# A change to a kernel

A Trainium2 kernel in raw Bass. Each change is traced through the code before it is run; then its result is given, and at the end why.

## The inputs

The reference program's inputs, by name, type and shape:

~~~text
L0_attn_x: float32 [32, 256, 128]
L0_attn_w_qkv: float32 [384, 128]
L0_attn_b_qkv: float32 [384]
L0_attn_w1_write: float32 [64, 128]
L0_attn_w2_write: float32 [64, 128]
L0_attn_w1_read: float32 [64, 128]
L0_attn_w2_read: float32 [64, 128]
L0_attn_w_out: float32 [128, 128]
L0_attn_b_out: float32 [128]
L0_attn_decay_logits: float32 [16]
L0_attn_bias_scale: float32 [16]
L0_ffn_Wg: float32 [128, 8]
L0_ffn_W1: float32 [8, 128, 256]
L0_ffn_W2: float32 [8, 128, 256]
L0_ffn_W3: float32 [8, 256, 128]
L0_c: float32 [32, 128]
L0_wmod: float32 [128, 768]
~~~

## The kernel

This version passes the check below. Parts that the changes do not touch are left out, as marked.

~~~python
import concourse.bass as bass
from concourse import mybir
from contextlib import ExitStack
fp32 = mybir.dt.float32
f32r = mybir.dt.float32r
bf16 = mybir.dt.bfloat16
i32 = mybir.dt.int32
u32 = mybir.dt.uint32
ALU = mybir.AluOpType
ACT = mybir.ActivationFunctionType
AX = mybir.AxisListType
P = 128
NB, T, D = 32, 256, 128
H, DH, PD = 16, 8, 4
NT = T // P
E, HF = 8, 256
NS, NM, NR = 6, 14, 6
COMP_K = ((0, 3, 0), (3, 2, 1), (5, 1, 2))
COMP_Q = ((0, 3, 0), (3, 2, 0), (5, 1, 0))
# ... lines 20 to 26 stand in the diff
RAW0 = NS * NM
TOP = NS * NV
SCALE = float(DH) ** -0.5
EPS = 1e-5
MASK = -1e30
class Signal:
    def __init__(self, sem, per):
        self.sem, self.per = sem, per
def wait(eng, signal, batch, k=None):
    value = batch * signal.per + (signal.per if k is None else k)
    if not isinstance(value, int) or value > 0:
        eng.wait_ge(signal.sem, value)
def settle(eng, settled):
    eng.sem_inc(settled, 1)
JOBS = [
# ... lines 42 to 50 left out
BANK = {name: bank for _, name, _, bank in JOBS}
def span(start, count):
    return slice(start, start + count) if isinstance(start, int) else bass.ds(start, count)
def one(batch):
    return span(batch, 1)
def live(batch):
    return not isinstance(batch, int) or 0 <= batch < NB
def before(n, b):
    bank, m = JOBS[n][3], n
    while True:
# ... lines 61 to 65 left out
        if isinstance(b, int) and b < -5:
            return None
def iterations(engine, body):
    for b in range(-4, 4):
        body(b, b % 2)
    with engine.Fori(2, NB // 2 - 2) as i:
        body(i * 2, 0)
        body(i * 2 + 1, 1)
# ... lines 74 to 77 left out
def build(nc, x, w_qkv, b_qkv, w1_write, w2_write, w1_read, w2_read, w_out, b_out,
          decay_logits, bias_scale, Wg, W1, W2, W3, c, wmod, out):
    with ExitStack() as whole:
# ... lines 81 to 83 left out
        def sem(name):
            held.append(nc.alloc_semaphore(name=name))
            return held[-1]
        def release(mark):
            with nc.Block() as block:
                @block.gpsimd
                def _(pool):
                    nc.clear_and_free_semaphores(held[mark:])
            del held[mark:]
        def signal(name, per=1):
            return Signal(sem(name), per)
        x_all = sb(whole, "x_all", [P, NB * NT * D])
# ... lines 96 to 99 left out
        pads = sb(whole, "pads", [P, 16, ROW])
        xg = nc.dram_tensor("xg", (XROWS, ROW), fp32).ap()
        yab = nc.dram_tensor("yab", (YROWS, D), fp32).ap()
        kq_rows = [nc.dram_tensor(f"kq_rows{n}", (2, TOP, H, T), bf16).ap() for n in range(2)]
# ... lines 104 to 122 left out
        ids = a("ids", [P, NB, NT, 2], i32)
# ... lines 124 to 132 left out
def setup(nc, stack, sem, sb, v):
    x, mod, ident = v["x"], v["mod"], v["ident"]
    w_proj, decay = v["w_proj"], v["decay"]
    with stack:
# ... lines 137 to 147 left out
        silu_c = s("silu_c", [P, NB])
        dist_i = s("dist_i", [P, P], i32); dist = s("dist", [P, P])
        steps_i = s("steps_i", [P, 2, P], i32); line_log = s("line_log", [6 * H, 1])
        e_i = s("e_i", [P, E], i32); eb_i = s("eb_i", [P, E], i32); ec_i = s("ec_i", [P, E], i32); no_i = s("no_i", [1, TILES], i32)
        tri0 = s("tri0", [P, P]); tri1 = s("tri1", [P, P])
        mask0 = s("mask0", [P, P]); mask1 = s("mask1", [P, P])
        ga_abs = s("ga_abs", [P, 2, NB]); ga_sign = s("ga_sign", [P, 2, NB]); ga_two = s("ga_two", [P, 2, NB])
# ... lines 155 to 165 left out
        with nc.Block() as block:
            @block.sync
            def _(sp):
                sp.dma_start(wq_raw[:], v["w_qkv"].rearrange("(m p) d -> p m d", p=P)).then_inc(ld_w, 16)
                for n, w in enumerate(("w1_write", "w1_read", "w2_write", "w2_read")):
                    sp.dma_start(wl_raw[:, n, :], v[w]).then_inc(ld_w, 16)
                sp.dma_start(wo_raw[:], v["w_out"]).then_inc(ld_w, 16)
                for n in range(8):
                    k = NB * NT // 8
                    sp.dma_start(v["x_all"][:, n * k * D:(n + 1) * k * D].rearrange("p (n d) -> p n d", d=D), xd[:, n * k:(n + 1) * k, :]).then_inc(ld_x, 16)
                sp.wait_ge(ld_x, 128)
            @block.gpsimd
            def _(pool):
# ... lines 179 to 184 left out
                nc.gpsimd.affine_select(out=ident[:], in_=ident[:], compare_op=ALU.not_equal, fill=1.0, base=0,
                                        pattern=[[-1, P]], channel_multiplier=1).then_inc(ident_ok, 1)
                step(nc.gpsimd.iota(dist_i[:], pattern=[[1, P]], base=0, channel_multiplier=-1))
                nc.gpsimd.tensor_scalar(dist[:], dist_i[:], 0.0, None, ALU.max)
                step(nc.gpsimd.iota(steps_i[:, 0, :], pattern=[[-1, P]], base=P, channel_multiplier=0))
                step(nc.gpsimd.iota(steps_i[:, 1, :], pattern=[[1, P]], base=0, channel_multiplier=0))
                nc.gpsimd.tensor_copy(v["line_decay"][:], steps_i[0:6 * H]).then_inc(cols_ok, 1)
                step(nc.gpsimd.iota(e_i[:], pattern=[[1, E]], base=0, channel_multiplier=0))
                nc.gpsimd.tensor_copy(v["iota8"][:], e_i[:])
# ... lines 194 to 200 stand in the diff
                step(nc.gpsimd.iota(ec_i[:], pattern=[[CAP, E]], base=0, channel_multiplier=1))
                nc.gpsimd.tensor_copy(v["ebase"][:], eb_i[:])
                nc.gpsimd.tensor_copy(v["ecol"][:], ec_i[:])
                nc.gpsimd.tensor_copy(v["tile_no"][:], no_i[:])
                step(nc.gpsimd.affine_select(out=tri1[:], in_=tri0[:], compare_op=ALU.is_gt, fill=0.0, base=0,
                                             pattern=[[1, P]], channel_multiplier=-1))
                nc.gpsimd.tensor_copy(v["trib"][:], tri1[:])
                step(nc.gpsimd.memset(v["pads"][:], 0.0))
                step(nc.gpsimd.iota(v["pads"][:, :, D:D + 1].bitcast(i32), pattern=[[P, 16], [0, 1]], base=2 * NB * T,
                                    channel_multiplier=1))
                step(nc.gpsimd.memset(mask0[:], 0.0))
                step(nc.gpsimd.affine_select(out=mask1[:], in_=mask0[:], compare_op=ALU.is_ge, fill=MASK, base=0,
                                             pattern=[[-1, P]], channel_multiplier=1))
# ... lines 214 to 217 left out
                for n in range(2):
                    for kq, half in ((0, 1), (1, 0)):
                        main = v["kq_rows"][n][kq, 0:RAW0].rearrange("(s r) h t -> r h s t", s=NS)[DH:NM]
                        pool.dma_start(main.rearrange("r h s t -> (r h) s t")[:, :, half * P:half * P + P],
                                       zero_rows[0:6 * H].unsqueeze(1).broadcast_to([6 * H, NS, P])).then_inc(v["zeros_stored"], 16)
                pool.wait_ge(exp_ok, 1)
                nc.gpsimd.affine_select(out=decay[:], in_=decay[:], compare_op=ALU.is_gt, fill=0.0, base=0,
                                        pattern=[[0, H], [1, P]], channel_multiplier=-1).then_inc(setup_done, 1)
                pool.wait_ge(setup_done, 1)
            @block.tensor
            def _(pe):
                pe.wait_ge(ident_ok, 1)
                pe.wait_ge(ld_c, 16 * 2)
                nc.tensor.transpose(tC[:, 256:256 + NB], c_raw[:], ident[0:NB, 0:NB]).then_inc(cT_ok, 1)
# ... lines 232 to 256 left out
            def _(act):
                act.dma_start(c_raw[:], v["c"]).then_inc(ld_c, 16)
                act.dma_start(wmod_sb[:], v["wmod"]).then_inc(ld_c, 16)
                act.dma_start(logit[:], v["decay_logits"].rearrange("(a n) -> a n", a=1).broadcast_to([P, H])).then_inc(ld_d, 16)
                act.dma_start(bscale[:], v["bias_scale"].rearrange("(a n) -> a n", a=1).broadcast_to([P, H])).then_inc(ld_v, 16)
                act.dma_start(bias_qkv[:], v["b_qkv"].rearrange("(a n) -> a n", a=1).broadcast_to([P, 3 * D])).then_inc(ld_v, 16)
# ... lines 263 to 265 left out
                nc.scalar.activation(silu_c[:], tC[:, 256:256 + NB], ACT.Silu).then_inc(silu_ok, 1)
# ... lines 267 to 280 left out
            def _(dve):
# ... lines 282 to 306 left out
                nc.vector.tensor_copy(log_rep[:], ez[:].unsqueeze(1).broadcast_to([P, 6, H])).then_inc(az_ok, 1)
# ... lines 308 to 328 left out
                nc.vector.tensor_tensor(gates, ga_abs[:], ga_two[:], ALU.mult).then_inc(gates_ok, 1)
                dve.wait_ge(gates_ok, 1)
                step(nc.vector.tensor_scalar(v["gate_bias"][:], mod[:, 2, :], bias_out[:], None, ALU.mult))
def attend(nc, whole, stack, sb, sem, signal, v):
    x_all, mod, ident = v["x_all"], v["mod"], v["ident"]
    run, onesb, trib, xg, kq_rows = v["run"], v["onesb"], v["trib"], v["xg"], v["kq_rows"]
# ... lines 335 to 337 left out
    with stack.enter_context(ExitStack()):
# ... lines 339 to 428 left out
        with nc.Block() as block:
            @block.sync
            def _(sp):
                def hold(signal, batch, k=None):
                    wait(sp, signal, batch, k)
                    settle(sp, sp_settled)
                def mod_rows(jb, par):
                    hold(staged, jb - 2)
                    sp.dma_start(mod_row[par][:].rearrange("p m d -> p (m d)"),
                                 v["mod_rows"][one(jb), 0:2 * D].broadcast_to([P, 2 * D])).then_inc(mod_loaded[par].sem, 16)
# ... lines 439 to 444 left out
                def spread(dst, parts, kq, done):
                    for s0, count, part in COMP_K if kq == 0 else COMP_Q:
                        src = parts[:, part:part + 1].broadcast_to([parts.shape[0], count, parts.shape[2]]) if kq == 0 else parts[:, 0:count]
                        sp.dma_start(dst[:, s0:s0 + count], src).then_inc(done, 16)
# ... lines 449 to 458 left out
                def load_rows(jb, par, half):
# ... lines 460 to 465 left out
                    done = rows_loaded[half].sem
                    sp.dma_start(KT[par][0:TOP, heads, :], kq_rows[par][0, :, heads, :]).then_inc(done, 16)
                    sp.dma_start(QF[par][0:RAW0, heads, :], kq_rows[par][1, 0:RAW0, heads, :]).then_inc(done, 16)
                    sp.dma_start(QI[par][RAW0:TOP, heads, :], kq_rows[par][1, RAW0:TOP, heads, :]).then_inc(done, 16)
                def load_peaks(jb, par, half):
                    hold(used[f"max{half}"], jb)
                    sp.dma_start(QF[par][TOP:TOP + 3, 8 * half:8 * half + 8, :], peakT[half][:]).then_inc(peak_loaded[half].sem, 16)
                def body(b, par):
                    if live(b + 1):
                        load_rows(b + 1, 1 - par, 1)
                    if live(b):
                        load_peaks(b, par, 1)
                    if live(b + 2):
                        store_lines(b + 2, par)
                        load_rows(b + 2, par, 0)
                    if live(b + 1):
                        load_peaks(b + 1, 1 - par, 0)
                    if live(b - 1):
                        mod_rows(b - 1, 1 - par)
                    if live(b + 3):
                        store_dims(b + 3, 1 - par)
                sp.wait_ge(v["mod_stored"], 16)
                sp.wait_ge(v["zeros_stored"], 16 * 4)
                sp.wait_ge(init, 2)
                iterations(sp, body)
            @block.tensor
            def _(pe):
# ... lines 493 to 523 left out
                def values_out(b, par, p):
# ... lines 525 to 529 left out
                    for n in range(2):
                        h = 2 * p + n
                        rows = slice(32 * (h % 4), 32 * (h % 4) + 32)
# ... lines 533 to 537 left out
                def job(n, b, par):
                    _, name, off, bk = JOBS[n]
# ... lines 540 to 610 left out
                def body(b, par):
                    for p in range(8):
                        if p == 0 and live(b) and not live(b - 1):
                            incidences(b, par, 0)
                        if live(b):
                            scores(b, par, p)
                        if p < 7 and live(b):
                            incidences(b, par, p + 1)
                        if p == 7 and live(b) and live(b + 1):
                            incidences(b + 1, 1 - par, 0)
                        small = [n for n, (slot, name, off, bk) in enumerate(JOBS) if slot == p]
                        for n in small[:1]:
                            job(n, b, par)
                        pb, pp = prescore(b, p)
                        if live(pb):
                            prescores(pb, par if p < 2 else 1 - par, pp)
                        for n in small[1:2]:
                            job(n, b, par)
                        if p > 0 and live(b):
                            values_out(b, par, p - 1)
                        if p == 0 and live(b - 1):
                            values_out(b - 1, 1 - par, 7)
                        for n in small[2:]:
                            job(n, b, par)
# ... lines 635 to 637 left out
            def _(dve):
                def body(b, par):
                    for p in range(8):
                        if p == 0 and live(b) and not live(b - 1):
                            weigh(b, 0)
                        if live(b):
                            wait(dve, sc_ready, b, p + 1)
                            wait(dve, weighed, b, p + 1)
                            diag = sc[:, :, 0:512].rearrange("p n (t k) -> p n t k", t=2)[:, :, :, 0:P]
                            nc.vector.tensor_tensor(diag, diag, tt[p % 2][:], ALU.add).then_inc(added.sem, 1)
                        if p < 7 and live(b):
                            weigh(b, p + 1)
                        if p == 7 and live(b) and live(b + 1):
                            weigh(b + 1, 0)
                        pb, pp = prescore(b, p)
                        if live(pb):
                            half, i = pp // 4, 2 * (pp % 4)
                            wait(dve, pre_ready, pb, pp + 1)
                            nc.vector.reduce_max(peak[half][:, i:i + 2, :],
                                                 pre[:, :, 0:3 * P].rearrange("p n (g k) -> p n g k", g=3), AX.X)\
                              .then_inc(maxed.sem, 1)
                            if pp % 4 == 3:
                                split_peaks(pb, half)
                        extras(b, par, p)
                def weigh(b, p):
                    wait(dve, inc_ready, b, p + 1)
                    wait(dve, added, b, p - 1)
                    nc.vector.tensor_tensor(
                        tt[p % 2][:], inc[:], decay[:, 2 * p:2 * p + 2, :].unsqueeze(2).broadcast_to([P, 2, NT, P]),
                        ALU.mult).then_inc(weighed.sem, 1)
                def split_peaks(jb, half):
# ... lines 669 to 674 left out
                    nc.vector.tensor_scalar(part[:, :, 0, :], peak_q[:], -1.0, None, ALU.mult).then_inc(peak_step.sem, 1)
                    wait(dve, peak_step, jb, 4 * half + 2)
                    nc.vector.scalar_tensor_tensor(out=peak_rest[:, 0], in0=peak_q[:], scalar=-1.0, in1=part[:, :, 0, :],
                                                   op0=ALU.mult, op1=ALU.subtract).then_inc(peak_step.sem, 1)
# ... lines 679 to 682 left out
                def first_stats(jb):
                    wait(dve, normed, jb - 1)
                    settle(dve, dve_settled)
                    for t in range(NT):
                        nc.vector.bn_stats(st1[:, t, :], x_all[:, span(jb * T + t * D, D)]).then_inc(stats.sem, 1)
# ... lines 688 to 693 left out
                def extras(b, par, p):
# ... lines 695 to 726 left out
                    if p == 3 and live(b - 3):
                        jb, mine = b - 3, stage[1 - par]
# ... lines 729 to 734 left out
                        nc.vector.tensor_tensor(run[:], run[:], hot_sum[:, 0, :], ALU.add).then_inc(route_step.sem, 1)
# ... lines 736 to 740 left out
                        nc.vector.tensor_tensor(run[:], run[:], hot_sum[:, 1, :], ALU.add).then_inc(run_added.sem, 1)
# ... lines 742 to 746 left out
                        nc.vector.tensor_scalar(eg1[:], egap[:], 1.0, None, ALU.add).then_inc(route_step.sem, 1)
# ... lines 748 to 751 left out
                        nc.vector.reciprocal(mine[:, :, 0, D + 1], eg1[:]).then_inc(route_step.sem, 1)
# ... lines 753 to 757 left out
                    if p == 6 and live(b - 1):
# ... lines 759 to 761 left out
                        nc.vector.tensor_tensor(xs, bank[BANK["res"]][:, 0:T], xs, ALU.add).then_inc(used["res"].sem, 1)
# ... lines 763 to 765 left out
                        for t in range(NT):
                            nc.vector.bn_stats(st2[:, t, :], x_all[:, span(jb * T + t * D, D)]).then_inc(stats2.sem, 1)
# ... lines 768 to 789 left out
                def heads_norm(jb, half):
# ... lines 791 to 797 left out
                    nc.vector.tensor_tensor(
                        attn[:, :, 64 * half:64 * half + 64].rearrange("p t (q d) -> p t q d", d=DH), B[:, :, :, 0:DH],
                        rden[:].unsqueeze(3).broadcast_to([P, NT, 8, DH]), ALU.mult).then_inc(used[f"head{half}"].sem, 1)
# ... lines 801 to 815 left out
            def _(act):
                def evacuate(name, jb, par):
                    B = bank[BANK[name]]
                    wait(act, ready[name], jb)
                    done = used[name].sem
                    if name == "norm":
                        wait(act, ready["v"], jb - 2)
                        nc.scalar.activation(hT[par][:, 1:T + 1], B[:, 0:T], ACT.Identity, bias=mod[:, 0, one(jb)],
                                             scale=mod[:, 1, one(jb)]).then_inc(done, 1)
                    elif name == "kq":
# ... lines 826 to 829 left out
                        last.then_inc(done, 1)
# ... lines 831 to 833 left out
                    elif name == "lineT":
                        wait(act, line_low, jb - 1)
                        nc.scalar.activation(line_val[:, 0:2 * T], B[0:6 * H, :], ACT.Copy).then_inc(done, 1)
                    elif name[:-1] == "line":
# ... lines 838 to 840 left out
                        nc.scalar.activation(lines[:, :, t, :], B[:, 0:256].rearrange("p (s i) -> p s i", s=4), ACT.Copy).then_inc(done, 1)
                    elif name == "v":
                        wait(act, pv_ready, jb - 2)
                        nc.scalar.activation(VP[par][:, :, :, 0:DH], B[:, 0:T].rearrange("p (t h d) -> p t h d", t=NT, d=DH),
                                             ACT.Copy).then_inc(done, 1)
                    elif name[:-1] == "max":
                        half = int(name[-1])
                        wait(act, peak_loaded[half], jb - 1)
                        nc.scalar.activation(peakT[half][:], B[0:24, 0:T], ACT.Copy).then_inc(done, 1)
                    elif name == "attnT":
                        nc.scalar.activation(attnT[:], B[:, 0:T], ACT.Copy).then_inc(done, 1)
                    elif name == "out":
                        wait(act, ready["res"], jb - 1)
                        nc.scalar.activation(yT[:], B[:, 0:T], ACT.Identity, bias=v["gate_bias"][:, one(jb)],
                                             scale=mod[:, 2, one(jb)]).then_inc(done, 1)
                    elif name == "norm2":
                        wait(act, ready["route"], jb - 1)
                        nc.scalar.activation(h2T[:], B[:, 0:T], ACT.Copy).then_inc(done, 1)
# ... lines 859 to 867 left out
                def body(b, par):
                    for p in range(8):
                        if live(b):
                            exponentials(b, p)
                        small = [(name, off) for slot, name, off, bk in JOBS if slot == p and live(b + off)]
                        for name, off in small:
                            if name[:-1] != "head" and name not in ("res", "route", "rank"):
                                evacuate(name, b + off, (par + off) % 2)
                        if p == 0 and live(b - 1):
                            heads_out(b - 1, 1)
                        if p == 4 and live(b):
                            heads_out(b, 0)
                        if p == 6 and live(b + 3):
                            wait(act, dim_rested, b + 3)
                            nc.scalar.activation(dim_part[:, 1], dim_rest[:], ACT.Copy).then_inc(dim_mid.sem, 1)
                        if p == 0 and live(b + 2):
                            wait(act, line_decayed, b + 2)
                            wait(act, lines_stored, b + 1)
                            nc.scalar.activation(line_part[:, 0, :], line_val[:], ACT.Copy).then_inc(line_high.sem, 1)
                        if p == 2 and live(b + 2):
                            wait(act, line_rested, b + 2)
                            nc.scalar.activation(line_part[:, 1, :], line_rest[:], ACT.Copy).then_inc(line_mid.sem, 1)
                        if p == 4 and live(b + 3):
                            wait(act, crossed, b + 3)
                            wait(act, sums, b + 2)
                            nc.scalar.activation(square[:].rearrange("p (k t) r h -> p k t (r h)", k=2), cross_all, ACT.Square).then_inc(squares.sem, 1)
                        if p == 5 and live(b + 3):
                            wait(act, clamped, b + 3)
                            nc.scalar.activation(norm_ln[:], norm_sq[:], ACT.Ln).then_inc(logged.sem, 1)
                            wait(act, logged, b + 3)
                            wait(act, newton_step, b + 2)
                            nc.scalar.activation(root[:], norm_ln[:], ACT.Exp, scale=-0.5).then_inc(rooted.sem, 1)
                        if p == 2 and live(b - 3):
                            wait(act, gapped, b - 3)
                            wait(act, probs, b - 4)
                            nc.scalar.activation(egap[:], gap[:], ACT.Exp).then_inc(gap_exp.sem, 1)
# ... lines 904 to 906 left out
            def _(pool):
                def body(b, par):
                    for p in range(8):
                        if p == 0 and live(b + 2):
                            decayed(b + 2)
                        if p == 0 and live(b - 2):
                            inverse_std(b - 2, var2, mv2, ve2, norm_step2, rs2, rstd2, normed2)
                            normalise(b - 2, rstd2, mv2, rs2, xhat2, norm_step2, normed2, staged)
                            modulate(b - 2, par)
                        if p == 1 and live(b + 2):
                            wait(pool, line_high, b + 2)
                            nc.gpsimd.tensor_tensor(line_rest[:], line_val[:], line_part[:, 0, :], ALU.subtract).then_inc(line_rested.sem, 1)
                        if p == 2 and live(b + 2):
                            wait(pool, line_mid, b + 2)
                            nc.gpsimd.tensor_tensor(line_part[:, 2, :], line_rest[:], line_part[:, 1, :], ALU.subtract).then_inc(line_low.sem, 1)
                        if p == 3 and live(b + 3):
                            crosses(b + 3)
                        if p == 4 and live(b - 3):
                            scatter(b - 3, 1 - par)
                        if p == 5 and live(b + 3):
                            wait(pool, dim_high, b + 3)
                            nc.gpsimd.tensor_tensor(dim_rest[:], dim_val[:], dim_part[:, 0], ALU.subtract).then_inc(dim_rested.sem, 1)
                        if p == 6 and live(b + 3):
                            line_values(b + 3)
                        if p == 7 and live(b + 3):
                            wait(pool, dim_mid, b + 3)
                            nc.gpsimd.tensor_tensor(dim_part[:, 2], dim_rest[:], dim_part[:, 1], ALU.subtract).then_inc(dim_low.sem, 1)
                        if p == 7 and live(b + 4):
                            inverse_std(b + 4, var, mv1, ve1, norm_step, rs1, rstd, normed)
                            normalise(b + 4, rstd, mv1, rs1, xhat, norm_step, normed, ready["norm"])
                def inverse_std(jb, var, mv, ve, stepped, rs, done, last_read):
                    wait(pool, var, jb)
                    settle(pool, pool_settled)
                    nc.gpsimd.tensor_scalar(ve[:], mv[:, :, 1], EPS, None, ALU.add).then_inc(stepped.sem, 1)
                    wait(pool, stepped, jb, 1)
                    wait(pool, last_read, jb - 1)
                    nc.gpsimd.tensor_tensor(rs[:], ve[:], v["neg_half"][:], ALU.pow).then_inc(done.sem, 1)
                def normalise(jb, rstd, mv, rs, xhat, stepped, done, read):
                    each = [P, NT, D]
                    wait(pool, read, jb - 1)
                    nc.gpsimd.tensor_tensor(xhat[:], x_all[:, span(jb * T, T)].rearrange("p (t d) -> p t d", t=NT),
                                            mv[:, :, 0:1].broadcast_to(each), ALU.subtract).then_inc(stepped.sem, 1)
                    wait(pool, rstd, jb)
                    wait(pool, stepped, jb, 2)
                    nc.gpsimd.tensor_tensor(xhat[:], xhat[:], rs[:].unsqueeze(2).broadcast_to(each), ALU.mult)\
                      .then_inc(done.sem, 1)
# ... lines 953 to 960 left out
                    nc.gpsimd.tensor_copy(stage[par][:, :, :, D].bitcast(i32), v["ids"][:, one(jb)].rearrange("p b t k -> p (b t) k"))
# ... lines 962 to 975 left out
                def crosses(jb):
# ... lines 977 to 979 left out
                    for n in range(2):
                        k2 = slice(NT * n, NT * n + NT)
                        p1 = lines[:, n].rearrange("p t (i h) -> p t i h", h=H)
                        p2 = lines[:, 2 + n].rearrange("p t (j h) -> p t j h", h=H)
                        for t in range(NT):
                            last = nc.gpsimd.tensor_tensor(
                                outer[:, NT * n + t].rearrange("p (i j) h -> p i j h", i=PD),
                                p1[:, t].unsqueeze(2).broadcast_to([P, PD, PD, H]), p2[:, t].unsqueeze(1).broadcast_to([P, PD, PD, H]),
                                ALU.mult)
# ... lines 989 to 994 left out
                    for r, (f0, f1) in enumerate(((11, 14), (13, 7), (6, 9))):
                        last = nc.gpsimd.tensor_tensor(cross_last[:, :, :, r, :], by_kind[:, :, :, f0, :], by_kind[:, :, :, f1, :], ALU.subtract)
                    last.then_inc(crossed.sem, 1)
                def line_values(jb):
                    wait(pool, rooted, jb)
                    a0, a1 = newton
                    nc.gpsimd.tensor_tensor(a0[:], root[:], root[:], ALU.mult).then_inc(newton_step.sem, 1)
                    wait(pool, newton_step, jb, 1)
                    nc.gpsimd.tensor_tensor(a1[:], a0[:], norm_half[:], ALU.mult).then_inc(newton_step.sem, 1)
                    wait(pool, newton_step, jb, 2)
                    nc.gpsimd.tensor_tensor(a0[:], a1[:], three_halves[:].unsqueeze(2).broadcast_to([P, KT2, H]), ALU.add)\
                      .then_inc(newton_step.sem, 1)
                    wait(pool, newton_step, jb, 3)
                    nc.gpsimd.tensor_tensor(a1[:], a0[:], root[:], ALU.mult).then_inc(newton_step.sem, 1)
                    wait(pool, newton_step, jb, 4)
                    nc.gpsimd.tensor_tensor(a0[:], a1[:], v["line_scale"][:], ALU.mult).then_inc(newton_step.sem, 1)
                    wait(pool, newton_step, jb, 5)
                    wait(pool, ready["lineT"], jb - 1)
                    nc.gpsimd.tensor_tensor(line_tok[:].rearrange("p (k t) r h -> p k t r h", k=2),
                                            cross_all.rearrange("p k t (r h) -> p k t r h", h=H),
                                            a0[:].rearrange("p (k t) h -> p k t h", k=2).unsqueeze(3).broadcast_to([P, 2, NT, 6, H]), ALU.mult)\
                      .then_inc(line_turn.sem, 1)
                def decayed(jb):
                    wait(pool, used["lineT"], jb)
                    nc.gpsimd.tensor_tensor(
                        line_val[:, 2 * T:3 * T].rearrange("p (n k) -> p n k", n=2),
                        line_val[:, 0:2 * T].rearrange("p (n k) -> p n k", n=4)[:, 0:4:3, :],
                        v["line_decay"][:], ALU.mult).then_inc(line_decayed.sem, 1)
                pool.wait_ge(init, 2)
                iterations(pool, body)
                wait(pool, scattered, NB - 1)
def experts(nc, whole, sb, sem, signal, v):
# ... lines 1027 to 1033 stand in the diff
        w_hi = a("w_hi", [P, E, H2], f32r)
        w_lo = a("w_lo", [P, E, H2], f32r)
        w3 = a("w3", [P, E, 2, D])
        gate_row = a("gate_row", [P, NB, D])
        count_i = a("count_i", [1, E], i32)
        tiles_i = a("tiles_i", [1, E], i32)
        cum = [a(f"cum{n}", [1, E + 4]) for n in range(4)]
        is_past = a("is_past", [1, TILES, E])
        past_tiles = a("past_tiles", [1, TILES, E])
        expert_f = a("expert_f", [1, TILES])
        before_f = a("before_f", [1, TILES])
        tile_base = a("tile_base", [1, TILES])
        row_f = a("row_f", [1, TILES])
        expert_i = a("expert_i", [1, TILES + RING], i32)
        row_i = a("row_i", [1, TILES], i32)
        pad_at = a("pad_at", [P, E], i32)
        xt = [a(f"xt{n}", [P, ROW]) for n in range(RING)]
        x_hi = [a(f"x_hi{n}", [P, P], f32r) for n in range(2)]
        x_lo = [a(f"x_lo{n}", [P, P], f32r) for n in range(2)]
        silu = [a(f"silu{n}", [P, HF]) for n in range(2)]
# ... lines 1054 to 1068 stand in the diff
        x_loaded = [signal(f"x_loaded{n}", 16) for n in range(RING)]
        x_turned, x_high, x_low = signal("x_turned", RING), signal("x_high", RING), signal("x_low", RING)
# ... lines 1071 to 1096 stand in the diff
                for e in range(E):
                    for n, w in enumerate(("W1", "W2")):
# ... lines 1099 to 1122 stand in the diff
                nc.tensor.matmul(y[0][:, 0:E], onesb[:], run[:], start=True, stop=True).then_inc(counted, 1)
                def turn_x(i, r):
                    wait(pe, x_loaded[r % RING], i + r // RING)
                    wait(pe, x_low, i, r - 1)
                    nc.tensor.transpose(xT[r % 2][:, 0:P], xt[r % RING][:, 0:D], ident[:]).then_inc(x_turned.sem, 1)
                def upward(i, r, e):
                    if isinstance(i, int) and i == 0 and r == 0:
# ... lines 1130 to 1133 left out
                    nc.tensor.matmul(out, x_hi[r % 2][:], w_hi[:, span(e, 1), :].rearrange("p e h -> p (e h)"), start=True, stop=False)
                    nc.tensor.matmul(out, x_hi[r % 2][:], w_lo[:, span(e, 1), :].rearrange("p e h -> p (e h)"), start=False, stop=False)
                    nc.tensor.matmul(out, x_lo[r % 2][:], w_hi[:, span(e, 1), :].rearrange("p e h -> p (e h)"), start=False, stop=True)\
                      .then_inc(up_ready.sem, 1)
                def turn_h(i, r):
                    wait(pe, hidden, i, r + 1)
                    wait(pe, h_kept, i, r - 1)
                    for m in range(2):
                        last = nc.tensor.transpose(hT[r % 2][:, m * P:(m + 1) * P], hid[r % 2][:, m * P:(m + 1) * P], ident[:])
                    last.then_inc(h_turned.sem, 1)
                def down(i, r, e):
                    wait(pe, h_kept, i, r + 1)
                    wait(pe, y_scaled, i, r - 1)
                    for m in range(2):
                        last = nc.tensor.matmul(y[r % 2][:, 0:D], hidT[r % 2][:, m * P:(m + 1) * P],
# ... lines 1149 to 1158 stand in the diff
                        if exists(i, r - 1):
# ... lines 1160 to 1169 stand in the diff
                turn_x(0, 1)
                tiles(pe, body)
# ... lines 1172 to 1185 stand in the diff
                        if exists(i, r + 2):
                            x_first(i, r + 2)
                        if exists(i, r - 1):
                            keep_h(i, r - 1)
                def keep_h(i, r):
                    wait(act, h_turned, i, r + 1)
                    wait(act, y_ready, i, r - 1)
                    nc.scalar.activation(hidT[r % 2][:], hT[r % 2][:, 0:HF], ACT.Copy).then_inc(h_kept.sem, 1)
# ... lines 1194 to 1206 stand in the diff
                def step(ins):
                    ins.then_inc(table_step, 1)
                    n[0] += 1
                    dve.wait_ge(table_step, n[0])
                for k in range(3):
                    nc.vector.memset(cum[k][:], 0.0)
                nc.vector.memset(cum[3][:], 0.0)
                step(nc.vector.memset(expert_i[:], 0))
                dve.wait_ge(counted, 1)
                nc.vector.tensor_tensor(pad_at[:], y[0][:, 0:E], v["ecol"][:], ALU.add).then_inc(pads_known, 1)
                step(nc.vector.tensor_scalar(count_i[:], y[0][0:1, 0:E], float(P - 1), None, ALU.add))
                step(nc.vector.tensor_scalar(tiles_i[:], count_i[:], 7, None, ALU.logical_shift_right))
                step(nc.vector.tensor_copy(cum[0][:, 4:], tiles_i[:]))
                for k, by in enumerate((1, 2, 4)):
                    step(nc.vector.tensor_tensor(cum[k + 1][:, 4:], cum[k][:, 4:], cum[k][:, 4 - by:E + 4 - by], ALU.add))
                each = [1, TILES, E]
                step(nc.vector.tensor_tensor(is_past[:], v["tile_no"][:].unsqueeze(2).broadcast_to(each),
                                             cum[3][:, 4:].unsqueeze(1).broadcast_to(each), ALU.is_ge))
                nc.vector.reduce_sum(expert_f[:], is_past[:], AX.X)
                step(nc.vector.tensor_tensor(past_tiles[:], is_past[:], cum[0][:, 4:].unsqueeze(1).broadcast_to(each), ALU.mult))
                nc.vector.tensor_scalar(expert_i[:, 2:TILES + 2], expert_f[:], float(E - 1), None, ALU.min).then_inc(tables_known, 1)
                step(nc.vector.reduce_sum(before_f[:], past_tiles[:], AX.X))
                step(nc.vector.scalar_tensor_tensor(out=tile_base[:], in0=before_f[:], scalar=-1.0, in1=v["tile_no"][:],
                                                    op0=ALU.mult, op1=ALU.add))
                step(nc.vector.tensor_scalar(row_f[:], expert_f[:], float(CAP), None, ALU.mult))
                nc.vector.scalar_tensor_tensor(out=row_i[:], in0=tile_base[:], scalar=float(P), in1=row_f[:],
                                               op0=ALU.mult, op1=ALU.add).then_inc(tables_known, 1)
                for e in range(E):
                    dve.wait_ge(w_high, e + 1)
                    nc.vector.tensor_tensor(w_lo[:, e, :], w_raw[:, e].rearrange("p n h -> p (n h)"),
                                            w_hi[:, e, :].bitcast(fp32), ALU.subtract).then_inc(w_low, 1)
                def x_rest(i, r):
                    wait(dve, x_high, i, r + 1)
                    nc.vector.tensor_tensor(x_lo[r % 2][:], xT[r % 2][:, 0:P], x_hi[r % 2][:].bitcast(fp32),
                                            ALU.subtract).then_inc(x_low.sem, 1)
# ... lines 1242 to 1254 stand in the diff
                        if exists(i, r + 2):
                            x_rest(i, r + 2)
                        if exists(i, r - 2):
                            scale_y(i, r - 2)
# ... lines 1259 to 1296 stand in the diff
    import numpy as _np
    import concourse.bacc as _bacc
    from concourse import mybir as _mybir
    from concourse.bass_utils import run_bass_kernel_spmd as _run
    nc = _bacc.Bacc("TRN2", target_bir_lowering=False, num_devices=1)
    arrays, args = {}, []
    for name in _INS:
        arr = _np.ascontiguousarray(inputs[name])
        arrays[f"in_{name}"] = arr
        args.append(nc.dram_tensor(f"in_{name}", arr.shape, _mybir.dt.from_np(arr.dtype), kind="ExternalInput").ap())
    out = nc.dram_tensor("out", (NB, T, D), _mybir.dt.float32, kind="ExternalOutput").ap()
    build(nc, *args, out)
    return _run(nc, [arrays], core_ids=[0]).results[0]["out"]
~~~

## The check

Each version is built for the chip and then run in the instruction-level simulator with its race detector on. The run must end, and the outputs must be finite and agree with the reference within bounds. A version can fail by a data race, a semaphore race, a deadlock, NaN or inf, wrong values, a read of memory that it has not written, or a refusal by the build. The simulator fills memory that was never written with NaN and refuses most reads of bytes that still belong to an earlier tile. The race detector takes semaphore waits and drains, with what follows from them, as order. Queue order serves between TensorE's matmuls and transposes, except in the row-tile case below; on another engine it does not order a compute instruction's write after an earlier compute instruction's read, whatever the distance. It also counts as data races, when nothing orders them, two engines on one PSUM bank and 32-partition quadrant, reads included; two matmuls from different row tiles of one tiling mode into one bank and quadrant; and two Pool instructions in which different Q7 cores both read or both write the same 16 partitions, the cores being counted from each operand's start partition. A wait on an engine's compute instruction covers its earlier compute instructions. Most reads of SBUF or PSUM bytes last written under another tensor's name are refused, padding included.

## Change 1, to the kernel above

~~~diff
--- before.py
+++ after.py
@@ -20,7 +20,7 @@
 CAP = NB * T + P
 ROW = D + 2
 TILES = 136
-RING = 8
+RING = 16
 XROWS = E * CAP + 8 * P
 YROWS = 2 * NB * T + 16 * P
 NV = NM + NR
@@ -194,7 +194,7 @@
                 nc.gpsimd.memset(v["neg_half"][:], -0.5)
                 nc.gpsimd.memset(v["onesb"][:], 1.0)
                 nc.gpsimd.memset(v["run"][:], 0.0)
-                nc.gpsimd.iota(v["ids"][:], pattern=[[T, NB], [P, NT], [NB * T, 2]], base=0, channel_multiplier=1)
+                nc.gpsimd.iota(v["ids"][:], pattern=[[NT, NB], [1, NT], [NB * T, 2]], base=0, channel_multiplier=NB * NT)
                 nc.gpsimd.iota(eb_i[:], pattern=[[CAP, E]], base=0, channel_multiplier=0)
                 nc.gpsimd.iota(no_i[:], pattern=[[1, TILES]], base=0, channel_multiplier=0)
                 nc.gpsimd.memset(tri0[:], 1.0)
@@ -1027,7 +1027,7 @@
     H2 = 2 * HF
     x_all, run, onesb, pads, xg, yab = v["x_all"], v["run"], v["onesb"], v["pads"], v["xg"], v["yab"]
     ident = v["ident"]
-    QB = NB // 2
+    QN = NB * NT // 4
     with whole.enter_context(ExitStack()) as stack:
         a = lambda name, shape, dt=fp32: sb(stack, name, shape, dt)
         w_raw = a("w_raw", [P, E, 2, HF])
@@ -1054,15 +1054,17 @@
         hid = [a(f"hid{n}", [P, HF]) for n in range(2)]
         hidT = [a(f"hidT{n}", [P, HF]) for n in range(2)]
         y_out = [a(f"y_out{n}", [P, D]) for n in range(4)]
-        ya = [a(f"ya{n}", [P, QB, NT, D]) for n in range(2)]
-        yb = [a(f"yb{n}", [P, QB, NT, D]) for n in range(2)]
+        ya = [a(f"ya{n}", [P, QN, D]) for n in range(4)]
+        yb = [a(f"yb{n}", [P, QN, D]) for n in range(3)]
+        yb.append(w_raw[:].rearrange("p e n h -> p (e n h)")[:, 0:QN * D].rearrange("p (n d) -> p n d", d=D))
         ps = lambda name, shape: stack.enter_context(nc.psum_tensor(name, shape, fp32))
         up = [ps(f"up{n}", [P, H2]) for n in range(2)]
         xT = [ps(f"xT{n}", [P, 512]) for n in range(2)]
         hT = [ps(f"hidT_ps{n}", [P, 512]) for n in range(2)]
         y = [ps(f"y{n}", [P, 512]) for n in range(2)]
         w_loaded = [sem(f"w_loaded{n}") for n in range(4)]
-        w3_loaded, gates_loaded, padded = (sem(n) for n in ("w3_loaded", "gates_loaded", "padded"))
+        w3_loaded, gates_loaded, spare_padded = (sem(n) for n in ("w3_loaded", "gates_loaded", "spare_padded"))
+        padded = [sem(f"padded{n}") for n in range(3)]
         w_high, w_low = sem("w_high"), sem("w_low")
         sending, counted, table_step, pads_known, tables_known = (
             sem(n) for n in ("sending", "counted", "table_step", "pads_known", "tables_known"))
@@ -1071,26 +1073,32 @@
         up_ready, silued, hidden = signal("up_ready", RING), signal("silued", RING), signal("hidden", RING)
         h_turned, h_kept = signal("h_turned", RING), signal("h_kept", RING)
         y_ready, y_scaled = signal("y_ready", RING), signal("y_scaled", RING)
-        y_sent = [signal(f"y_sent{n}", 32) for n in range(4)]
-        y_loaded = [sem(f"y_loaded{n}") for n in range(2)]
+        y_sent = [signal(f"y_sent{n}", 4 * RING) for n in range(4)]
+        y_loaded = [sem(f"y_loaded{n}") for n in range(4)]
         paired, gated, summed, stored = signal("paired"), signal("gated"), signal("summed"), sem("stored")
-        BODIES = TILES // RING
+        LAST = TILES // RING
+        yab_rows = yab[0:2 * NB * T, :].rearrange("(k p n) d -> k p n d", k=2, p=P)
         outd = v["out"].rearrange("b (t p) d -> p b t d", p=P)
         def tiles(engine, body):
-            body(0)
-            with engine.Fori(1, BODIES - 1) as i:
-                body(i)
-            body(BODIES - 1)
+            body(0, RING)
+            with engine.Fori(1, LAST) as i:
+                body(i, RING)
+            body(LAST, TILES % RING)
+        def known(engine, table, count, most):
+            _, values = nc.values_load_multi_w_load_instructions(
+                table[0:1, count], engines=[engine], min_val=0, max_val=most,
+                skip_runtime_bounds_check_because="the table is worked out from counts on the chip and bounded there")
+            return values
+        def quarter(c):
+            return c // 4, slice(4 * (c % 4), 4 * (c % 4) + 4)
+        def pad(dma, engine, group, done):
+            rows = known(engine, pad_at, slice(group[0], group[-1] + 1), E * CAP - P)
+            for e, row in zip(group, rows):
+                dma(xg[span(row, P), :], pads[:, e, :]).then_inc(done, 16)
         def tile_at(i, r):
             return i * RING + r
         def exists(i, r):
             return not isinstance(i, int) or 0 <= i * RING + r < TILES
-        def add_x(dve, c):
-            q, b0 = c // 8, 2 * (c % 8)
-            mine = ya[q][:, b0:b0 + 2]
-            wait(dve, gated, c)
-            nc.vector.tensor_tensor(mine, mine, x_all[:, c * 512:(c + 1) * 512].rearrange("p (b t d) -> p b t d", b=2, t=NT),
-                                    ALU.add).then_inc(summed.sem, 1)
         with nc.Block() as block:
             @block.sync
             def _(sp):
@@ -1099,24 +1107,27 @@
                         sp.dma_start(w_raw[:, e, n, :], v[w][e]).then_inc(w_loaded[e // 2], 16)
                 sp.dma_start(gate_row[:].rearrange("p b d -> p (b d)"),
                              v["mod_rows"][:, 2 * D:3 * D].unsqueeze(0).broadcast_to([P, NB, D])).then_inc(gates_loaded, 16)
-                sp.wait_ge(padded, 16 * E + 16)
+                sp.wait_ge(pads_known, 1)
+                pad(sp.dma_start, mybir.EngineType.SP, range(0, 4), padded[0])
+                sp.wait_ge(padded[0], 16 * 4)
+                sp.wait_ge(padded[1], 16 * 4)
+                sp.wait_ge(spare_padded, 16)
                 sp.wait_ge(tables_known, 2)
-                def body(i):
-                    for r in range(RING):
-                        row = sp.value_load(row_i[0:1, span(tile_at(i, r), 1)], min_val=0, max_val=XROWS - P)
+                def body(i, count):
+                    rows = known(mybir.EngineType.SP, row_i, span(tile_at(i, 0), count), XROWS - P)
+                    for r, row in enumerate(rows):
                         if not (isinstance(i, int) and i == 0):
                             wait(sp, y_sent[r % 4], i - 1, 16 * (r // 4 + 1))
                         sp.dma_start(xt[r][:], xg[span(row, P), :]).then_inc(x_loaded[r].sem, 16)
                 tiles(sp, body)
                 for n in range(4):
                     sp.wait_ge(y_sent[n].sem, 16 * (TILES // 4))
-                for q in range(2):
-                    sp.dma_start(ya[q][:], yab[q * QB * T:(q + 1) * QB * T, :].rearrange("(b t p) d -> p b t d", t=NT, p=P))\
-                      .then_inc(y_loaded[q], 16)
+                for q in range(4):
+                    sp.dma_start(ya[q][:], yab_rows[0, :, q * QN:(q + 1) * QN]).then_inc(y_loaded[q], 16)
                 for c in range(16):
-                    q, b0 = c // 8, 2 * (c % 8)
+                    q, n = quarter(c)
                     wait(sp, summed, c)
-                    sp.dma_start(outd[:, 2 * c:2 * c + 2], ya[q][:, b0:b0 + 2]).then_inc(stored, 16)
+                    sp.dma_start(outd[:, 2 * c:2 * c + 2], ya[q][:, n].rearrange("p (b t) d -> p b t d", t=NT)).then_inc(stored, 16)
                 sp.wait_ge(stored, 16 * 16)
             @block.tensor
             def _(pe):
@@ -1149,10 +1160,9 @@
                                                 w3[:, span(e, 1), m, :].rearrange("p e d -> p (e d)"),
                                                 start=(m == 0), stop=(m == 1))
                     last.then_inc(y_ready.sem, 1)
-                def body(i):
-                    expert = [pe.value_load(expert_i[0:1, span(tile_at(i, r), 1)], min_val=0, max_val=E - 1)
-                              for r in range(RING + 2)]
-                    for r in range(RING):
+                def body(i, count):
+                    expert = known(mybir.EngineType.PE, expert_i, span(tile_at(i, 0), count + 2), E - 1)
+                    for r in range(count):
                         upward(i, r, expert[r + 2])
                         if exists(i, r + 2):
                             turn_x(i, r + 2)
@@ -1160,10 +1170,10 @@
                             turn_h(i, r - 1)
                         if exists(i, r - 2):
                             down(i, r - 2, expert[r])
-                    if isinstance(i, int) and i == BODIES - 1:
-                        turn_h(i, RING - 1)
-                        down(i, RING - 2, expert[RING])
-                        down(i, RING - 1, expert[RING + 1])
+                    if isinstance(i, int) and i == LAST:
+                        turn_h(i, count - 1)
+                        down(i, count - 2, expert[count])
+                        down(i, count - 1, expert[count + 1])
                 pe.wait_ge(tables_known, 1)
                 pe.wait_ge(w3_loaded, 16)
                 turn_x(0, 0)
@@ -1172,14 +1182,17 @@
             @block.scalar
             def _(act):
                 act.dma_start(w3[:], v["W3"].rearrange("e (m p) d -> p e m d", p=P)).then_inc(w3_loaded, 16)
+                act.dma_start(xg[E * CAP:XROWS, :].rearrange("(n p) d -> p n d", p=P), pads[:, 8:16, :]).then_inc(spare_padded, 16)
+                act.wait_ge(pads_known, 1)
+                pad(act.dma_start, mybir.EngineType.Activation, range(4, 8), padded[1])
                 for e in range(E):
                     act.wait_ge(w_loaded[e // 2], 64)
                     nc.scalar.activation(w_hi[:, e, :], w_raw[:, e].rearrange("p n h -> p (n h)"), ACT.Copy).then_inc(w_high, 1)
                 def x_first(i, r):
                     wait(act, x_turned, i, r + 1)
                     nc.scalar.activation(x_hi[r % 2][:], xT[r % 2][:, 0:P], ACT.Copy).then_inc(x_high.sem, 1)
-                def body(i):
-                    for r in range(RING):
+                def body(i, count):
+                    for r in range(count):
                         wait(act, up_ready, i, r + 1)
                         wait(act, hidden, i, r - 1)
                         nc.scalar.activation(silu[r % 2][:], up[r % 2][:, 0:HF], ACT.Silu).then_inc(silued.sem, 1)
@@ -1194,13 +1207,11 @@
                 x_first(0, 0)
                 x_first(0, 1)
                 tiles(act, body)
-                keep_h(BODIES - 1, RING - 1)
+                keep_h(LAST, TILES % RING - 1)
                 for n in range(4):
                     act.wait_ge(y_sent[n].sem, 16 * (TILES // 4))
-                for q in range(2):
-                    rows = NB * T + q * QB * T
-                    act.dma_start(yb[q][:], yab[rows:rows + QB * T, :].rearrange("(b t p) d -> p b t d", t=NT, p=P))\
-                      .then_inc(y_loaded[q], 16)
+                for q in range(4):
+                    act.dma_start(yb[q][:], yab_rows[1, :, q * QN:(q + 1) * QN]).then_inc(y_loaded[q], 16)
             @block.vector
             def _(dve):
                 n = [0]
@@ -1242,13 +1253,13 @@
                 def scale_y(i, r):
                     wait(dve, y_ready, i, r + 1)
                     if r >= 4:
-                        wait(dve, y_sent[r % 4], i, 16)
+                        wait(dve, y_sent[r % 4], i, 16 * (r // 4))
                     elif not (isinstance(i, int) and i == 0):
-                        wait(dve, y_sent[r % 4], i - 1, 32 if r >= 0 else 16)
+                        wait(dve, y_sent[r % 4], i - 1, 4 * RING + 16 * (r // 4))
                     nc.vector.tensor_scalar(y_out[r % 4][:], y[r % 2][:, 0:D], xt[r % RING][:, D + 1:D + 2], None, ALU.mult)\
                       .then_inc(y_scaled.sem, 1)
-                def body(i):
-                    for r in range(RING):
+                def body(i, count):
+                    for r in range(count):
                         wait(dve, silued, i, r + 1)
                         wait(dve, h_turned, i, r - 1)
                         nc.vector.tensor_tensor(hid[r % 2][:], silu[r % 2][:], up[r % 2][:, HF:H2], ALU.mult).then_inc(hidden.sem, 1)
@@ -1259,38 +1270,39 @@
                 x_rest(0, 0)
                 x_rest(0, 1)
                 tiles(dve, body)
-                scale_y(BODIES - 1, RING - 2)
-                scale_y(BODIES - 1, RING - 1)
-                for c in range(16):
-                    q, b0 = c // 8, 2 * (c % 8)
-                    if c % 8 == 0:
-                        dve.wait_ge(y_loaded[q], 32)
-                    mine = ya[q][:, b0:b0 + 2]
-                    nc.vector.tensor_tensor(mine, mine, yb[q][:, b0:b0 + 2], ALU.add).then_inc(paired.sem, 1)
-                    if c > 0:
-                        add_x(dve, c - 1)
-                add_x(dve, 15)
+                scale_y(LAST, TILES % RING - 2)
+                scale_y(LAST, TILES % RING - 1)
+                dve.wait_ge(gates_loaded, 16)
+                def gate(c):
+                    q, n = quarter(c)
+                    mine = ya[q][:, n].rearrange("p (b t) d -> p b t d", t=NT)
+                    wait(dve, paired, c)
+                    nc.vector.tensor_tensor(mine, mine, gate_row[:, 2 * c:2 * c + 2].unsqueeze(2).broadcast_to([P, 2, NT, D]),
+                                            ALU.mult).then_inc(gated.sem, 1)
+                def add_x(c):
+                    q, n = quarter(c)
+                    wait(dve, gated, c)
+                    nc.vector.tensor_tensor(ya[q][:, n], ya[q][:, n], x_all[:, c * 512:(c + 1) * 512].rearrange("p (n d) -> p n d", d=D),
+                                            ALU.add).then_inc(summed.sem, 1)
+                for c in range(18):
+                    if c < 16:
+                        q, n = quarter(c)
+                        if c % 4 == 0:
+                            dve.wait_ge(y_loaded[q], 32)
+                        nc.vector.tensor_tensor(ya[q][:, n], ya[q][:, n], yb[q][:, n], ALU.add).then_inc(paired.sem, 1)
+                    if 0 <= c - 1 < 16:
+                        gate(c - 1)
+                    if 0 <= c - 2:
+                        add_x(c - 2)
             @block.gpsimd
             def _(pool):
-                pool.dma_start(xg[E * CAP:XROWS, :].rearrange("(n p) d -> p n d", p=P), pads[:, 8:16, :]).then_inc(padded, 16)
-                pool.wait_ge(pads_known, 1)
-                for e in range(E):
-                    nc.gpsimd.indirect_dma_start(xg[0:E * CAP, :], bass.IndirectOffsetOnAxis(pad_at[:, e:e + 1], 0),
-                                                 pads[:, e, :], None).then_inc(padded, 16)
-                def body(i):
-                    for r in range(RING):
+                def body(i, count):
+                    for r in range(count):
                         wait(pool, y_scaled, i, r + 1)
                         settle(pool, sending)
                         nc.gpsimd.indirect_dma_start(yab, bass.IndirectOffsetOnAxis(xt[r][:, D:D + 1].bitcast(i32), 0),
                                                      y_out[r % 4][:], None).then_inc(y_sent[r % 4].sem, 16)
                 tiles(pool, body)
-                pool.wait_ge(gates_loaded, 16)
-                for c in range(16):
-                    q, b0 = c // 8, 2 * (c % 8)
-                    mine = ya[q][:, b0:b0 + 2]
-                    wait(pool, paired, c)
-                    nc.gpsimd.tensor_tensor(mine, mine, gate_row[:, 2 * c:2 * c + 2].unsqueeze(2).broadcast_to([P, 2, NT, D]),
-                                            ALU.mult).then_inc(gated.sem, 1)
 _INS = ["x", "w_qkv", "b_qkv", "w1_write", "w2_write", "w1_read", "w2_read", "w_out", "b_out", "decay_logits", "bias_scale"]
 _INS = ["L0_attn_" + n for n in _INS] + ["L0_ffn_Wg", "L0_ffn_W1", "L0_ffn_W2", "L0_ffn_W3", "L0_c", "L0_wmod"]
 def kernel(**inputs):
~~~

### Trace

1. The hunks in order.
 - `RING` 8 to 16: `xt`, `x_loaded`, every `signal(..., RING)`, `expert_i` width 152.
 - `ids` iota: row numbers for `yab`.
 - `QB` becomes `QN = 16`.
 - `ya` has four quarters; `yb` has three plus a view of `w_raw`.
 - Semaphores: `padded` list, `spare_padded`, four `y_loaded`, `y_sent` per 64.
 - `tiles` passes a count; `known`, `quarter` and `pad` are new; the old `add_x` goes.
 - SP: half the pads, table loads in one call, loads and stores by quarter.
 - PE: table loads in one call, tail by `count`.
 - ACT: spare pads, the other pads, `yb` loads.
 - DVE: `scale_y` wait values, gating moved here.
 - Pool: pads and gating removed.

2. Trip counts. 136 // 16 = 8 and 136 % 16 = 8, so `body(0, 16)`, i = 1..7 with 16, `body(8, 8)`: 16 + 112 + 8 = 136. Inside `Fori`, `exists` is always true; the furthest index is i = 7, r + 2 = 17, tile 129, which exists. In the last body r + 2 is allowed only while 128 + r + 2 < 136, so r ≤ 5. Counts hold.

3. Are the token rows still consistent? The new id is 64p + 2b + t + 8192k; maximum for k = 0 is 127·64 + 63 = 8191, so it is a permutation of 0..8191. `yab_rows` is "(k p n) d" with n = 64, so row = 8192k + 64p + n, giving n = 2b + t. Quarter q takes n from 16q; chunk c takes four n at 16(c//4) + 4(c%4) = 4c, batches 2c and 2c+1. `x_all[:, c*512:...]` is also four 128-wide blocks from 4c, and `outd[:, 2*c:2*c+2]` agrees. Pad ids start at 16384 and end below 16384 + 2048 = `YROWS`. Lines 962 to 975 are left out; the printed use of `ids` is only the staged row number.

4. `y_sent`. Slots are r % 4, four sends per full body, 4·16 = 64 = `4 * RING`. `scale_y(0, 4)` waits 16: tile 0 sent. `scale_y(i, 13)` waits 64i + 48: tiles 1, 5, 9 of this body sent. With r = -2 in body i: -2 // 4 = -1, so 64(i-1) + 48; slot 2, tile 14 of the previous body, after tiles 2, 6, 10. With r = 0 in body 1: 64, all four of body 0. The tail `scale_y(8, 6)` waits 512 + 16. The final wait is 16·34 = 544 = 8·64 + 32. Could two sends on one semaphore be in flight, so that partial increments meet a wait? The next send in a slot follows a `y_scaled` whose DVE write waited for the former send's full count, so only one is outstanding.

5. Is `xt[r]` overwritten early? SP waits 64(i-1) + 16(r//4 + 1): for r = 15, 64(i-1) + 64, tile 15 of the previous body sent. That send waited on `y_scaled`, which follows DVE's read of column D+1 and, through `y_ready`, PE's transpose. `turn_x(i, 16)` uses `x_loaded[0]` with batch i + 1, value 16(i + 2), which is SP's next load of `xt[0]`. SP's next body needs tile (i, 0) sent, and tile (i, 0) is scaled at r = 2, before PE needs that load: no cycle.

6. Tables. PE loads `expert_i` columns 16i to 16i + 17; the last is 128..137. Columns 0..151 are memset, 2..137 then written; `tables_known` ≥ 1 covers both. `expert[r]` in `down(i, r-2)` is column 16i + r, tile 16i + r - 2, because of the offset 2. The tail `expert[8]`, `expert[9]` are tiles 134 and 135. SP's rows are 128..135 at the end, within 136, after `tables_known` = 2. Eighteen values are held at once on PE instead of ten; the builder's register limit is not stated by the Trainium skill, so no verdict rests on it.

7. Pads. `ecol` is CAP·e + p, so partition 0 of `pad_at` is CAP·e + count, and `xg[span(row, P), :]` with `pads[:, e, :]` puts partition p at row + p, as the scatter did. The largest row is 7·8320 + 8192 = 8·8320 - 128 = `E * CAP - P`. Both loaders wait `pads_known`. SP then waits `padded[0]` 64, `padded[1]` 64 and `spare_padded` 16 before reading `xg`. The Trainium skill's DMA page says that only the full completion count shows the data landed; each wait is for the total of every DMA on that semaphore. The unused `padded[2]` harms nothing.

8. Does ACT's new wait make a cycle? ACT waits `pads_known`; DVE increments it after `counted`, before its first `w_high` wait. `counted` comes from a PE matmul on `onesb` and `run`. The lines between 1115 and 1122 stay unseen only where unchanged. SP's weight loads precede its own wait. No cycle in the printed lines.

9. The view `yb[3]`. It covers 2048 of the 4096 fp32 in `w_raw`, under the same tensor name. Readers are ACT's `w_hi` copies and DVE's `w_lo` subtractions. ACT's load follows the wait of 544 on all four `y_sent`; those sends follow DVE's `y_scaled`, which follow the `w_lo` loop, which waited `w_high` for all eight. Both readers, and the weight DMAs waited by `w_loaded`, are ordered before the write.

10. DVE tail. For c = 0: pair 0. For c = 1: pair 1, gate 0 after `paired` 1. For c = 2: pair 2, gate 1, add 0 after `gated` 1. For c = 17: add 15. Each in-place step waits on the previous step's semaphore; a wait or an explicit drain is needed there because VectorE's automatic per-op DRAIN does not make a read-after-write safe. `y_loaded[q]` ≥ 32 means both halves landed. The `gates_loaded` wait, removed from Pool, reappears before `gate`. All operands are SBUF starting at partition 0. SP's store waits `summed`.

11. Space. `ya` stays at 32 KiB per partition, `yb` falls from 32 to 24 KiB, `xt` grows 4160 B and `expert_i` 32 B: a net fall. Thirteen more semaphores are allocated; the total cannot be formed.

12. Do the other per-RING signals keep alignment? `x_low`, `hidden`, `h_kept` and `y_ready` rise 16 per body; in body 8 the base is 128 and `keep_h(8, 7)` waits 136, matched by `turn_h(8, 7)`. Parity r % 2 survives since 16 is even.

13. No fault follows from the printed lines. The riskiest new access is the load into `w_raw` through `yb[3]`; it is closed by `act.wait_ge(y_sent[n].sem, 16 * (TILES // 4))`. What remains is the multi-value load's behaviour in the build. The forecast is a pass.

Verdict before the run: it passes the check (chance of passing: 83 in 100).

### Result

The version passed the check. It also gave the right result on a Trainium2 chip.

## Why change 1 passed

A near version deadlocked:

~~~text
DeadlockException: Deadlock detected!
simulate(): machine quiescent with 8 timeline(s) still parked — deadlock:
  The program has branches, so an instruction said to be still to come may never run.
  Core 0: DVE is stuck at I-10478 (TensorTensor, kernel.py:1280): paired (Sem153) is 16 and must be >= 17. Everything found on this core that adds to it has run; DVE I-10472 (TensorTensor, kernel.py:1292) is the last in program order.
  Core 0: PE is stuck at I-10734 (EventSemaphore, just after kernel.py:1159): barrier_Pool_Activation_PE_DVE_SP_release (Sem97) is 0 and must be >= 1. PL I-10741 (EventSemaphore) would add 4, but comes 1 instruction after I-10740, where PL is stuck.
[cut]
~~~

From that version to this one:

~~~diff
--- before.py
+++ after.py
@@ -1127,5 +1127,5 @@
                 for c in range(16):
                     q, n = quarter(c)
-                    wait(sp, summed, c + 1)
+                    wait(sp, summed, c)
                     sp.dma_start(outd[:, 2 * c:2 * c + 2], ya[q][:, n].rearrange("p (b t) d -> p b t d", t=NT)).then_inc(stored, 16)
                 sp.wait_ge(stored, 16 * 16)
@@ -1277,10 +1277,10 @@
                     q, n = quarter(c)
                     mine = ya[q][:, n].rearrange("p (b t) d -> p b t d", t=NT)
-                    wait(dve, paired, c + 1)
+                    wait(dve, paired, c)
                     nc.vector.tensor_tensor(mine, mine, gate_row[:, 2 * c:2 * c + 2].unsqueeze(2).broadcast_to([P, 2, NT, D]),
                                             ALU.mult).then_inc(gated.sem, 1)
                 def add_x(c):
                     q, n = quarter(c)
-                    wait(dve, gated, c + 1)
+                    wait(dve, gated, c)
                     nc.vector.tensor_tensor(ya[q][:, n], ya[q][:, n], x_all[:, c * 512:(c + 1) * 512].rearrange("p (n d) -> p n d", d=D),
                                             ALU.add).then_inc(summed.sem, 1)
~~~

One place that can break is the count in the rewritten tail. `wait` computes `value = batch * signal.per + (signal.per if k is None else k)`, so with `per` 1 it already asks for one more than the index it is given. `wait(dve, paired, c)` in `gate` therefore asks for c + 1, the number of pair additions up to and including chunk c. There are 16 additions, and `gate(15)` asks for 16, issued in trip 16 after all of them. `add_x(15)` asks for 16 of `gated` and the last store for 16 of `summed`; each has 16 suppliers.

The near version passed c + 1, which asks for c + 2. Chunks 0 to 14 still passed, since the pair addition of c + 1 stands just before `gate(c)`; `gate(15)` asked for 17. The message says just that: DVE I-10478 has `paired` at 16 and needs 17, and I-10472, a pair addition by its line 1292, is the last that adds to it. The PE line is the block's closing barrier, a consequence. The same slip in `add_x` and in SP's wait on `summed` also asks for 17 of 16; neither was run alone. The rule, that a wait never asks for more than the increments, comes from the code and is confirmed by the message.

The trace in hindsight. The forecast was right. Step 10 decided it: it read `gate 0 after paired 1` and add 0 after `gated` 1 off the code, which fixes each wait at c + 1, but it did not write out the last count, 16 of 16. Step 8 is false where it says that lines "between 1115 and 1122 stay unseen only where unchanged": the diff prints that whole stretch, unchanged lines included, SP's waits and PE's opening among it. Other counts agree on recounting: 544, 528, 136, thirteen semaphores, 4160 B. Step 3 left the staging lines open and step 6 the register limit; the result settles that 18 values held on PE build and run, and that the multi-value load works.

To carry over. When a loop's waits are moved to another engine or into a new pipelined tail, work out the last trip's wait value with the helper's own added unit and compare it with the total number of increments.
